# A change to a kernel

A Trainium2 kernel in raw Bass. Each change is traced through the code before it is run; then its result is given, and at the end why.

## The inputs

From the reference program:

~~~python
kernel_name = 'mk_prb_d2_jaxref_r8_0fd839'
~~~

The reference program's inputs, by name, type and shape:

~~~text
L0_attn_x: float32 [8, 512, 128]
L0_attn_W_qkv: float32 [128, 384]
L0_attn_W_proj: float32 [128, 128]
L0_attn_b_proj: float32 [128]
L0_attn_lambda_q1: float32 [4]
L0_attn_lambda_k1: float32 [4]
L0_attn_lambda_q2: float32 [4]
L0_attn_lambda_k2: float32 [4]
L0_attn_subln_w: float32 [8]
L0_ffn_weight: float32 [128, 128]
L0_ffn_bias: float32 [128]
L1_attn_w_qkv: float32 [128, 384]
L1_attn_w_proj: float32 [128, 128]
L1_ffn_k0: bool [256, 512]
L1_ffn_k1: bool [512, 512]
L1_ffn_k2: bool [512, 128]
L1_ffn_s0: float32 []
L1_ffn_s1: float32 []
L1_ffn_s2: float32 []
~~~

## The kernel

This version passes the check below. Parts that the changes do not touch are left out, as marked.

~~~python
from contextlib import ExitStack
import numpy as np
import concourse.bass as bass
from concourse import mybir
ALU = mybir.AluOpType
ACT = mybir.ActivationFunctionType
AX = mybir.AxisListType
F32 = mybir.dt.float32
F32R = mybir.dt.float32r
BF16 = mybir.dt.bfloat16
I32 = mybir.dt.int32
U8 = mybir.dt.uint8
P = 128
NSEQ, N, D = 8, 512, 128
T = N // P
H, HD = 16, 8
UNITS, BODIES = 24, 12
L0_UNITS = 2 * NSEQ
STEPS = 16
PARTS = 3
DQK = (4, 8)
SHIFT_ROW = 96
STACK = SHIFT_ROW + PARTS
SCALE = (4 ** -0.5, 8 ** -0.5)
BOUND = (60.0, 84.0)
NORM_LIMIT = tuple(b * b * (1 - 2.0 ** -6) for b in BOUND)
VW = HD + 1
VHEAD = 2 * VW
VROW = (H - 1) * VHEAD + 32 + 2
FF = 512
NF = FF // P
BLOCK = 32
FP6_MAX = 7.5
SCALE_EPS = 1e-30
EPS = 1e-5
FLT_MAX = float(np.finfo(np.float32).max)
SQUARE_CLAMP = 2e19
LAMBDA_INIT = 0.8 - 0.6 * float(np.exp(-0.3 * 12))
RSQRT_SEED = float(0x5F3759DF)
NEWTON = 3
RSQRT_OPS = 2 + 3 * NEWTON
GEN_USES = H * T + 1
def prep_of(u):
    if u < 14:
        return 0 if u % 2 == 0 else None
    return 1 if u < UNITS - 2 else None
def quantises(u):
    return u == 0 or (u % 2 == 1 and u < 14)
TAKER = dict(x_t="act", v="act", out_t="act", quant_t="act", ff0="act", ff1="act", ff2="act", q="dve", k="dve", q_norm="dve",
# ... lines 50 to 52 left out
    def put(step, *job):
        at[step].append(job)
    kind = prep_of(u) if u < UNITS else None
# ... lines 56 to 111 left out
PROLOGUE_JOBS = ["x_t", "q", "k", "v", "q_norm", "k_norm", "flag"]
def count_jobs(u, taker=None):
    return sum(taker in (None, TAKER[j[0]]) for js in jobs_of(u).values() for j in js)
def jobs_before(B, B0, taker=None):
    first = sum(taker in (None, TAKER[j]) for j in PROLOGUE_JOBS) + sum(count_jobs(u, taker) for u in range(2 * B0))
    return first + (B - B0) * (count_jobs(2 * B0, taker) + count_jobs(2 * B0 + 1, taker))
def jobs_through(B, B0, h, name):
    taker = TAKER[name]
    n = jobs_before(B, B0, taker) + (count_jobs(2 * B0, taker) if h else 0)
    for js in jobs_of(2 * B0 + h).values():
        for j in js:
            n = n + (TAKER[j[0]] == taker)
            if j[0] == name:
                return n
    raise AssertionError(name)
class Jobs:
    def __init__(self, dve, act, sems):
        self.n, self.sems, self.pos, self.made = dict(dve=dve, act=act), sems, 0, dve + act
        self.bank = [None, None]
        self.taken = {}
    def next(self, name):
        taker = TAKER[name[0]]
        got = self.pos % 2, self.made, self.n[taker]
        self.n[taker] = self.n[taker] + 1
        self.made = self.made + 1
        self.bank[self.pos % 2] = self.taken[name[0]] = self.sems[taker], self.n[taker]
        self.pos += 1
        return got
def rows(ap, n):
    return ap.unsqueeze(len(ap.shape)).broadcast_to(list(ap.shape) + [n])
def two_layers(nc, x_in, w_qkv0, w_proj0, b_proj0, lq1, lk1, lq2, lk2, subln, w_ffn0, b_ffn0,
               w_qkv1, w_proj1, k0, k1, k2, s0, s1, s2, rope, out):
    with ExitStack() as ctx:
        def sb(name, shape, dt):
            return ctx.enter_context(nc.sbuf_tensor(name, shape, dt))
        def sem(name):
            return ctx.enter_context(nc.semaphore(name))
        ps_s = ctx.enter_context(nc.psum_tensor("ps_s", [P, 2, 4, N // 2], F32))
        ps_pv = ctx.enter_context(nc.psum_tensor("ps_pv", [P, 2, N], F32))
        ps_misc = ctx.enter_context(nc.psum_tensor("ps_misc", [P, 2, N], F32))
        x_all = sb("x_all", [P, NSEQ, T, D], F32)
        q_stack = sb("q_stack", [P, 2, H, N], BF16)
        k_stack = sb("k_stack", [P, 2, H, N], BF16)
        probs = sb("probs", [P, 2, 2, 4, N // 2], F32)
# ... lines 156 to 163 left out
        qk_f = sb("qk_f", [P, N], F32)
        qk_parts = sb("qk_parts", [P, 2, PARTS, N], BF16)
        qk_sq = sb("qk_sq", [P, 2, N], BF16)
# ... lines 167 to 208 left out
        shift = sb("shift", [H, PARTS, N], BF16)
        ones = sb("ones", [P, 1], F32)
        parts_dram = nc.dram_tensor("parts_dram", [16, 2, 5, P, N], BF16, kind="Internal").ap()
        x_loaded = sem("x_loaded")
        waits_passed = sem("waits_passed")
        w0_loaded = sem("w0_loaded")
        w_loaded = sem("w_loaded")
        pool_made = sem("pool_made")
        ones_made = sem("ones_made")
        pads_made = sem("pads_made")
        act_zeroed = sem("act_zeroed")
        setup_ops = sem("setup_ops")
# ... lines 221 to 223 left out
        split_ops = sem("split_ops")
# ... lines 225 to 231 left out
        bound_ops = sem("bound_ops")
# ... lines 233 to 240 left out
        parts_written = sem("parts_written")
        qk_loaded = [sem("qk_loaded0"), sem("qk_loaded1")]
        shift_ops = sem("shift_ops")
        shift_loaded = sem("shift_loaded")
# ... lines 245 to 248 left out
        LN_OPS = 7 + RSQRT_OPS
        SPLIT_OPS = 5
        ROPE_OPS = 3
        QUANT_OPS, QUANT_SCALE_OPS = 13, 6
        COMBINE_OPS = 7 + RSQRT_OPS
        SHIFT_OPS = 3
        BOUND_OPS = 5
        FF_PARTS = 1 + 2 * NF
        W_DMAS = 19
        SETUP_FOR_PE, SETUP_OPS = 7, 19
        TAKEN = dict(dve=job_taken, act=job_taken_act)
        def wait(eng, s, value):
            if not isinstance(value, int) or value > 0:
                eng.wait_ge(s, value)
        def own_instruction(eng):
            eng.sem_inc(waits_passed, 1)
        def prep_index(B, B0, h):
            return B + 1 if B0 < 7 else 2 * B - 6 + h
        def unit_prep(B, B0, h):
            return B if B0 < 8 else 2 * B - 8 + h
        def next_unit_prep(B, B0, h):
            if h == 0:
                return unit_prep(B, B0, 1)
            return B + 1 if B0 < 7 else 2 * B - 6
        def ff_tiles(B, B0, h, kind):
            if kind in ("x_t", "ff0"):
                return (prep_index(B, B0, h) - 8) * FF_PARTS + (kind == "ff0")
            return (2 * B + h - 15) * FF_PARTS + (1 + NF if kind == "ff1" else FF_PARTS)
        def jobs_at(B, B0):
            return Jobs(jobs_before(B, B0, "dve"), jobs_before(B, B0, "act"), TAKEN)
        def layer_of(u):
            return 0 if u < L0_UNITS else 1
        def bodies(eng, body):
            body(0, 0)
            with eng.Fori(1, 7) as B:
                body(B, 1)
            body(7, 7)
            body(8, 8)
            with eng.Fori(9, 11) as B:
                body(B, 9)
            body(11, 11)
        block = ctx.enter_context(nc.Block())
        @block.sync
        def _(sp):
            x_dram = x_in.rearrange("b (p t) d -> b p (t d)", t=T)
            sp.dma_start(x_all[:, 0], x_dram[0].rearrange("p (t d) -> p t d", t=T)).then_inc(x_loaded, 16)
            sp.dma_start(w0_raw, w_qkv0[:, 0:2 * D]).then_inc(w0_loaded, 16)
            sp.dma_start(w0_v[:], w_qkv0[:, 2 * D:3 * D]).then_inc(w0_loaded, 16)
            sp.dma_start(w1_raw, w_qkv1[:, 0:2 * D]).then_inc(w_loaded, 16)
            sp.dma_start(w1_v[:], w_qkv1[:, 2 * D:3 * D]).then_inc(w_loaded, 16)
            sp.dma_start(wf_raw, w_ffn0).then_inc(w_loaded, 16)
            sp.dma_start(bias[:, 0, :], b_proj0.partition_broadcast(P)).then_inc(w_loaded, 16)
            sp.dma_start(bias[:, 1, :], b_ffn0.partition_broadcast(P)).then_inc(w_loaded, 16)
            for i, v in enumerate((lq1, lk1, lq2, lk2)):
                sp.dma_start(lam_in[:, i, :], v.partition_broadcast(P)).then_inc(w_loaded, 16)
            sp.dma_start(wp0[:], w_proj0).then_inc(w_loaded, 16)
            sp.dma_start(wp1[:], w_proj1).then_inc(w_loaded, 16)
            for i, v in enumerate((s0, s1, s2)):
                sp.dma_start(s_bc[:, i:i + 1], v.partition_broadcast(P)).then_inc(w_loaded, 16)
            sp.dma_start(k0_u8, k0.rearrange("(a p) f -> p a f", p=P)).then_inc(w_loaded, 16)
            sp.dma_start(k1_u8, k1.rearrange("(a p) f -> p a f", p=P)).then_inc(w_loaded, 16)
            sp.dma_start(k2_u8, k2.rearrange("(a p) f -> p a f", p=P)).then_inc(w_loaded, 16)
            sp.dma_start(trig[:], rope.rearrange("c p n -> p c n")).then_inc(w_loaded, 16)
            sp.dma_start(sub_col[:], subln).then_inc(w_loaded, 16)
            def write_parts(p):
                for i in range(2):
                    sp.wait_ge(split_ops, (2 * p + i + 1) * SPLIT_OPS)
                    own_instruction(sp)
                    sp.dma_start(parts_dram[p, i, 0:3].rearrange("a p n -> p a n"), qk_parts[:, i]).then_inc(parts_written, 16)
                sp.dma_start(parts_dram[p, 1, 3:5].rearrange("a p n -> p a n"), qk_parts[:, 1, 0:2]).then_inc(parts_written, 16)
            def load_unit(u, p, layer, h):
                d = DQK[layer]
                sp.wait_ge(parts_written, 48 * (p + 1))
                own_instruction(sp)
                wait(sp, scores_made, (u - 1) * 2 * STEPS)
                if isinstance(u, int) and u < 2:
                    sp.wait_ge(pads_made, 2 * u + 2)
                own_instruction(sp)
                for r in range(3):
                    a, b = r * PARTS * d, (r + 1) * PARTS * d
                    for i, stack, first in ((0, q_stack, 0), (1, k_stack, r)):
                        src = parts_dram[p, i, first:first + 3]
                        if layer == 0:
                            src = src.rearrange("a (d s h) n -> s (a d) (h n)", d=d, s=2)[h]
                        else:
                            src = src.rearrange("a (d h) n -> (a d) (h n)", d=d)
                        sp.dma_start(stack[a:b, h], src.rearrange("r (h n) -> r h n", h=H)).then_inc(qk_loaded[h], 16)
                sp.wait_ge(shift_ops, (u + 1) * SHIFT_OPS)
                own_instruction(sp)
                for i in range(PARTS):
                    sp.dma_start(q_stack[SHIFT_ROW + i:SHIFT_ROW + i + 1, h], shift[:, i, :]).then_inc(shift_loaded, 16)
            write_parts(0)
            load_unit(0, 0, 0, 0)
            for b in range(1, NSEQ):
                sp.dma_start(x_all[:, b], x_dram[b].rearrange("p (t d) -> p t d", t=T)).then_inc(x_loaded, 16)
            load_unit(1, 0, 0, 1)
            with sp.Fori(1, 8) as b:
                write_parts(b)
                load_unit(2 * b, b, 0, 0)
                load_unit(2 * b + 1, b, 0, 1)
            with sp.Fori(8, 12) as B:
                for h in range(2):
                    write_parts(2 * B - 8 + h)
                    load_unit(2 * B + h, 2 * B - 8 + h, 1, h)
        @block.gpsimd
        def _(pool):
            nc.gpsimd.memset(ident[:], 0.0).then_inc(pool_made, 1)
            pool.wait_ge(pool_made, 1)
            nc.gpsimd.affine_select(out=ident[:], in_=ident[:], compare_op=ALU.not_equal, fill=1.0, base=0,
                                    pattern=[[-1, P]], channel_multiplier=1).then_inc(pool_made, 1)
            nc.gpsimd.memset(ones[:], 1.0).then_inc(pool_made, 1)
            nc.gpsimd.memset(v_aug[:], 0.0).then_inc(pool_made, 1)
            nc.gpsimd.memset(norm_ok[:], 0.0).then_inc(pool_made, 1)
            nc.gpsimd.memset(row_max[:], 0.0).then_inc(pool_made, 1)
            nc.gpsimd.memset(probs[:, 1, 0, 0:2, :], 0.0).then_inc(pool_made, 1)
            pool.wait_ge(pool_made, 4)
            for h in range(2):
                own = v_aug[:, h, :, 0:H * VHEAD].rearrange("p t (h e) -> p t h e", h=H)
                nc.gpsimd.memset(own[:, :, :, VHEAD - 1:VHEAD], 1.0).then_inc(ones_made, 1)
            for h in range(2):
                nc.gpsimd.memset(q_stack[:, h].bitcast(F32), 0.0).then_inc(pads_made, 1)
                pool.wait_ge(act_zeroed, h + 1)
                pool.wait_ge(pads_made, 2 * h + 1)
                nc.gpsimd.memset(k_stack[SHIFT_ROW:P, h], 1.0).then_inc(pads_made, 1)
                pool.wait_ge(pads_made, 2 * h + 2)
            def copy_values(u, h, taken):
                pool.wait_ge(job_taken_act, taken)
                wait(pool, pv_made, (u - 1) * 2 * STEPS)
                own_instruction(pool)
                src = v_stage[:].rearrange("p t (h e) -> p t h e", h=H)
                dst = v_aug[:, h, :, 0:H * VHEAD].rearrange("p t (h e) -> p t h e", h=H)[:, :, :, VW:VW + HD]
                nc.gpsimd.tensor_copy(dst, src).then_inc(v_copied, 1)
            def low_part(dst, src, hi, n):
                pool.wait_ge(ff_hi, n)
                nc.gpsimd.tensor_tensor(dst, src, hi.bitcast(F32), ALU.subtract).then_inc(ff_lo, 1)
            def store(v, taken):
                pool.wait_ge(job_taken, taken)
                pool.dma_start(out[v].rearrange("(p t) d -> p t d", t=T), x_all[:, v]).then_inc(stored, 16)
            pool.wait_ge(ones_made, 2)
            copy_values(0, 0, 2)
            def body(B, B0):
                for h in range(2):
                    u = 2 * B0 + h
                    for s in range(STEPS):
                        if s == 1 and u < UNITS - 1:
                            own = h == 0 and u < L0_UNITS
                            if own:
                                taken = 2 if u == 0 else jobs_before(B, B0, "act")
                            elif h == 1:
                                taken = jobs_through(B, B0, 0, "v")
                            else:
                                taken = jobs_before(B, B0, "act")
                            copy_values(2 * B + h + 1, 1 - h, taken)
                        for name in jobs_of(u)[s]:
                            if name[0] == "x_t" and prep_of(u) == 1:
                                low_part(xn_lo[:], xn_t[:], xn_hi[:], ff_tiles(B, B0, h, "x_t") + 1)
                            if name[0] in ("ff0", "ff1"):
                                lo, hi = ((h0_lo, h0_hi), (h1_lo, h1_hi))[name[0] == "ff1"]
                                low_part(lo[:, name[1], :], ff_f[:], hi[:, name[1], :],
                                         ff_tiles(B, B0, h, name[0]) + name[1] + 1)
                            if name[0] == "project" and u > L0_UNITS:
                                store(2 * B + h - 17, jobs_through(B, B0, h, "project"))
            bodies(pool, body)
            store(NSEQ - 1, jobs_before(12, 12, "dve") + count_jobs(UNITS, "dve"))
            pool.wait_ge(stored, 16 * NSEQ)
        @block.scalar
        def _(act):
            act.wait_ge(pool_made, 7)
            for h in range(2):
                for i in range(H // 2):
                    zeros = probs[:, 1, 0, 0:2, :]
                    ins = nc.scalar.copy(k_stack[:, h, 2 * i:2 * i + 2].bitcast(F32), zeros)
                ins.then_inc(act_zeroed, 1)
            def job(jobs, name, B, B0, h):
                bank, made, n = jobs.next(name)
                ps = ps_misc[:, bank, :]
                kind = name[0]
                act.wait_ge(job_made, made + 1)
                if kind == "x_t":
                    if B0 is not None and prep_of(2 * B0 + h) == 1:
                        wait(act, ff_lo, ff_tiles(B, B0, h, kind) + 1 - FF_PARTS)
                        nc.scalar.copy(xn_t[:], ps).then_inc(job_taken_act, 1)
                        act.wait_ge(job_taken_act, n + 1)
                        nc.scalar.copy(xn_hi[:], xn_t[:]).then_inc(ff_hi, 1)
                    else:
                        nc.scalar.copy(xn_t[:], ps).then_inc(job_taken_act, 1)
                elif kind == "v":
                    wait(act, v_copied, 0 if B0 is None else 2 * B + 2 if B0 < 8 else 2 * B + h + 2)
                    nc.scalar.copy(v_stage[:].rearrange("p t d -> p (t d)"), ps).then_inc(job_taken_act, 1)
                elif kind == "out_t":
                    nc.scalar.copy(out_t[:], ps).then_inc(job_taken_act, 1)
                elif kind == "quant_t":
                    nc.scalar.copy(quant_t[:], ps).then_inc(job_taken_act, 1)
                elif kind == "ff2":
                    nc.scalar.mul(ff_out[:], ps, s_bc[:, 2:3]).then_inc(job_taken_act, 1)
                elif kind in ("ff0", "ff1"):
                    i = 0 if kind == "ff0" else 1
                    tile = ff_tiles(B, B0, h, kind) + name[1]
                    act.wait_ge(ff_lo, tile)
                    nc.scalar.activation(ff_f[:], ps, ACT.Relu, scale=s_bc[:, i:i + 1]).then_inc(job_taken_act, 1)
                    act.wait_ge(job_taken_act, n + 1)
                    nc.scalar.copy((h0_hi, h1_hi)[i][:, name[1], :], ff_f[:]).then_inc(ff_hi, 1)
            def run(jobs, names, B, B0, h):
                for name in names:
                    if TAKER[name[0]] == "act":
                        job(jobs, name, B, B0, h)
                    else:
                        jobs.next(name)
            run(Jobs(0, 0, TAKEN), [(name,) for name in PROLOGUE_JOBS], 0, None, 0)
            act.wait_ge(lam_summed, 1)
            nc.scalar.activation(small[:, 4:6], small[:, 2:4], ACT.Exp).then_inc(lam_exped, 1)
            def body(B, B0):
                jobs = jobs_at(B, B0)
                for h in range(2):
                    scale = SCALE[layer_of(2 * B0 + h)]
                    for s in range(STEPS):
                        for half in range(2):
                            k = ((2 * B + h) * STEPS + s) * 2 + half
                            wait(act, pv_made, k - 3)
                            act.wait_ge(scores_made, k + 1)
                            nc.scalar.activation(probs[:, s % 2, half], ps_s[:, half], ACT.Exp,
                                                 scale=scale).then_inc(exps_made, 1)
                        run(jobs, jobs_of(2 * B0 + h)[s], B, B0, h)
            bodies(act, body)
            run(jobs_at(12, 12), [j for js in jobs_of(UNITS).values() for j in js], 12, 12, 0)
        @block.tensor
        def _(pe):
            def transposes(dst, src):
                for t in range(T):
                    ins = nc.tensor.transpose(dst[:, t * P:(t + 1) * P], src(t), ident[:])
                return ins
            def job(jobs, name, B, B0, h):
                def after(kind):
                    pe.wait_ge(*jobs.taken[kind])
                if jobs.pos == 0:
                    wait(pe, job_taken, jobs.n["dve"])
                    wait(pe, job_taken_act, jobs.n["act"])
                elif jobs.bank[jobs.pos % 2]:
                    pe.wait_ge(*jobs.bank[jobs.pos % 2])
                ps = ps_misc[:, jobs.pos % 2, :]
                kind = name[0]
                layer = 0 if B0 is None or 2 * B0 + h < 14 else 1
                if kind == "w_t":
                    pe.wait_ge(w_loaded, 16 * W_DMAS)
                    pe.wait_ge(setup_ops, SETUP_OPS)
                    pe.wait_ge(quant_ops, QUANT_OPS)
                    ins = nc.tensor.transpose(ps[:, 0:P], quant[:, 0:P], ident[:])
                elif kind == "x_t":
                    p = 0 if B0 is None else prep_index(B, B0, h) - (name[-1] == "late")
                    pe.wait_ge(norm_ops, (p + 1) * LN_OPS)
                    ins = transposes(ps, lambda t: xn[:, t, :])
                elif kind in ("q", "k"):
                    after("x_t")
                    w = (w0_qk if layer == 0 else w1_qk)[:, 0 if kind == "q" else 1, :]
                    ins = nc.tensor.matmul(ps, w, xn_t[:], start=True, stop=True)
                elif kind == "v":
                    after("x_t")
                    w = (w0_v if layer == 0 else w1_v)[:]
                    for t in range(T):
                        ins = nc.tensor.matmul(ps[:, t * P:(t + 1) * P], xn_t[:, t * P:(t + 1) * P], w, start=True, stop=True)
                elif kind in ("q_norm", "k_norm"):
                    p = 0 if B0 is None else prep_index(B, B0, h) - (name[-1] == "late")
                    pe.wait_ge(bound_ops, BOUND_OPS * p + (1 if kind == "q_norm" else 2))
                    ins = nc.tensor.matmul(ps[0:32, :], head_sel[:, layer, :], qk_sq[:, 0 if kind == "q_norm" else 1, :],
                                           start=True, stop=True)
                elif kind == "flag":
                    p = 0 if B0 is None else prep_index(B, B0, h) - (name[-1] == "late")
                    pe.wait_ge(bound_ops, BOUND_OPS * p + 4)
                    ins = nc.tensor.matmul(ps[0:1, 0:1], norm_ok[:], ones[:], start=True, stop=True)
                elif kind == "quant_t":
# ... lines 519 to 521 left out
                elif kind == "quant_mm":
                    after("quant_t")
                    if B0 == 0 and h == 0:
                        after("w_t")
                    for t in range(T):
# ... lines 527 to 547 left out
                elif kind == "regroup":
                    G = 2 * (2 * B + h + name[2]) + name[1]
# ... lines 550 to 564 left out
                ins.then_inc(job_made, 1)
            def exact_max(u, p, layer, h, jobs):
                k = PARTS * PARTS * DQK[layer]
                pe.wait_ge(bound_ops, BOUND_OPS * (p + 1))
                own_instruction(pe)
                holds = pe.value_load(flags[0:1, bass.ds(p, 1)] if not isinstance(p, int) else flags[0:1, p:p + 1])
                with pe.If(holds != 32):
                    pe.wait_ge(qk_loaded[h], 48 * (u - h) + 96)
                    pe.wait_ge(job_taken, jobs.n["dve"])
                    pe.wait_ge(job_taken_act, jobs.n["act"])
                    base = GEN_USES * u + 2
                    own_instruction(pe)
                    with pe.Fori(0, H) as j:
                        for t in range(T):
                            pe.wait_ge(gen_taken, base + T * j + t - 1)
                            nc.tensor.matmul(ps_misc[:, t % 2, :], q_stack[0:k, h, j, t * P:(t + 1) * P],
                                             k_stack[0:k, h, j, :], start=True, stop=True).then_inc(gen_made, 1)
                    pe.wait_ge(gen_taken, base + T * H)
                    transposes(ps_misc[:, 0, :], lambda t: row_max[:, t * H:t * H + P]).then_inc(gen_made, 1)
# ... lines 584 to 586 left out
            def pv(B, h, s, half):
                k = ((2 * B + h) * STEPS + s) * 2 + half
                g, c = s // 4, s % 4
                pair, odd = g // 2, g % 2
                first = c == 0 and not odd
                pe.wait_ge(exps_made, k + 1)
                if first and half == 0:
                    wait(pe, pv_taken, 2 * (2 * B + h) + pair - 1)
                if s == 0 and half == 0:
                    pe.wait_ge(v_copied, 2 * B + h + 1)
                for j in range(4):
                    a = (4 * g + j) * VHEAD + (0 if odd else VW)
                    ins = nc.tensor.matmul(ps_pv[32 * j:32 * j + 32, pair, half * (N // 2):(half + 1) * (N // 2)],
                                           v_aug[:, h, c, a:a + 32], probs[:, s % 2, half, j, :],
                                           start=first and half == 0, stop=c == 3 and odd == 1 and half == 1)
                ins.then_inc(pv_made, 1)
            pe.wait_ge(pool_made, 3)
            pe.wait_ge(setup_ops, SETUP_FOR_PE)
            pe.wait_ge(w0_loaded, 32)
            jobs = Jobs(0, 0, TAKEN)
            for name in PROLOGUE_JOBS:
                job(jobs, (name,), 0, None, 0)
            exact_max(0, 0, 0, 0, jobs)
            def scores(B, h, s, half):
                k = ((2 * B + h) * STEPS + s) * 2 + half
                g, c = s // 4, s % 4
                wait(pe, exps_made, k - 1)
                for j in range(4):
                    ins = nc.tensor.matmul(ps_s[:, half, j, :], k_stack[0:STACK, h, 4 * g + j, c * P:(c + 1) * P],
                                           q_stack[0:STACK, h, 4 * g + j, half * (N // 2):(half + 1) * (N // 2)],
                                           start=True, stop=True)
                ins.then_inc(scores_made, 1)
            def body(B, B0):
                jobs = jobs_at(B, B0)
                for h in range(2):
                    u = 2 * B0 + h
                    for s in range(STEPS):
                        if s == 0:
                            pe.wait_ge(qk_loaded[h], 96 * (B + 1))
                            pe.wait_ge(shift_loaded, 48 * (2 * B + h + 1))
                        for half in range(2):
                            scores(B, h, s, half)
# ... lines 629 to 632 left out
                            elif B0 > 0:
                                pv(B - 1, 1, STEPS - 1, half)
                        if s == 12 and u < UNITS - 1:
                            exact_max(2 * B + h + 1, next_unit_prep(B, B0, h), layer_of(u + 1), 1 - h, jobs)
                        for name in jobs_of(u)[s]:
# ... lines 638 to 645 left out
        def _(dve):
            last = []
            def settled():
                if last:
                    dve.wait_ge(*last)
            def rsqrt(v, y, a, b, yi, s, base, n):
                dve.wait_ge(s, base + n)
# ... lines 653 to 664 left out
                return n
            def layer_norm(p, b):
                base = p * LN_OPS
                x = x_all[:, b]
                xc = tmp[:, 0, :].rearrange("p (t d) -> p t d", t=T)
                sq = tmp[:, 1, :].rearrange("p (t d) -> p t d", t=T)
                st = [stat[:, i, 0:T] for i in range(6)]
                settled()
                nc.vector.tensor_reduce(st[0], x, AX.X, ALU.add).then_inc(norm_ops, 1)
                dve.wait_ge(norm_ops, base + 1)
                nc.vector.tensor_scalar(st[1], st[0], 1.0 / D, None, ALU.mult).then_inc(norm_ops, 1)
                dve.wait_ge(norm_ops, base + 2)
                nc.vector.tensor_tensor(xc, x, rows(st[1], D), ALU.subtract).then_inc(norm_ops, 1)
                dve.wait_ge(norm_ops, base + 3)
                nc.vector.tensor_tensor(sq, xc, xc, ALU.mult).then_inc(norm_ops, 1)
                dve.wait_ge(norm_ops, base + 4)
                nc.vector.tensor_reduce(st[0], sq, AX.X, ALU.add).then_inc(norm_ops, 1)
                dve.wait_ge(norm_ops, base + 5)
                nc.vector.tensor_scalar(st[2], st[0], 1.0 / D, EPS, ALU.mult, ALU.add).then_inc(norm_ops, 1)
                n = rsqrt(st[2], st[3], st[4], st[5], stat_i[:, 0:T], norm_ops, base, 6)
                dve.wait_ge(norm_ops, base + n)
                nc.vector.tensor_tensor(xn[:], xc, rows(st[3], D), ALU.mult).then_inc(norm_ops, 1)
                assert n + 1 == LN_OPS
                last[:] = norm_ops, base + LN_OPS
            def quantise(occ, x, F, first=True, second=True):
                base = occ * QUANT_OPS
                nb = F // BLOCK
# ... lines 692 to 696 left out
                def step(ins):
                    ins.then_inc(quant_ops, 1)
                    count[0] += 1
                    last[:] = quant_ops, base + count[0]
                    dve.wait_ge(*last)
                if first:
                    step(nc.vector.tensor_reduce(amax, blk(x), AX.X, ALU.max, apply_absolute_value=True))
                    step(nc.vector.tensor_scalar(sc, amax, 1.0 / FP6_MAX, SCALE_EPS, ALU.mult, ALU.max))
# ... lines 705 to 718 left out
            def combine(occ):
# ... lines 720 to 736 left out
                n += 1
                dve.wait_ge(combine_ops, base + n)
                nc.vector.tensor_tensor(res.rearrange("p (h e) -> p h e", e=HD), o.rearrange("p (h e) -> p h e", e=HD),
                                        rows(st[3], HD), ALU.mult).then_inc(combine_ops, 1)
                assert n + 1 == COMBINE_OPS
                last[:] = combine_ops, base + COMBINE_OPS
            def split(p, i):
                base = (2 * p + i) * SPLIT_OPS
                r = tmp[:, 1, :]
                part = [qk_parts[:, i, a, :] for a in range(PARTS)]
                settled()
                nc.vector.tensor_copy(part[0], qk_f[:]).then_inc(split_ops, 1)
                nc.vector.tensor_tensor(qk_sq[:, i, :], qk_f[:], qk_f[:], ALU.mult).then_inc(bound_ops, 1)
                dve.wait_ge(split_ops, base + 1)
                nc.vector.tensor_tensor(r, qk_f[:], part[0], ALU.subtract).then_inc(split_ops, 1)
                dve.wait_ge(split_ops, base + 2)
                nc.vector.tensor_copy(part[1], r).then_inc(split_ops, 1)
                dve.wait_ge(split_ops, base + 3)
                nc.vector.tensor_tensor(r, r, part[1], ALU.subtract).then_inc(split_ops, 1)
                dve.wait_ge(split_ops, base + 4)
                nc.vector.tensor_copy(part[2], r).then_inc(split_ops, 1)
                last[:] = split_ops, base + SPLIT_OPS
            def job(jobs, name, B, B0, h):
                bank, made, n = jobs.next(name)
                if TAKER[name[0]] == "act":
                    return
                ps = ps_misc[:, bank, :]
                tiles = ps.rearrange("p (t d) -> p t d", t=T)
                kind = name[0]
                u = None if B0 is None else 2 * B0 + h
                layer = 0 if B0 is None or u < 14 else 1
                p = 0 if B0 is None else prep_index(B, B0, h) - (name[-1] == "late")
                dve.wait_ge(job_made, made + 1)
                settled()
                def taken(ins):
                    ins.then_inc(job_taken, 1)
                    last[:] = job_taken, n + 1
                if kind == "w_t":
                    taken(nc.vector.tensor_copy(wf_t[:], ps[:, 0:P]))
                elif kind in ("q", "k"):
                    i = 0 if kind == "q" else 1
                    wait(dve, parts_written, 48 * p)
                    if layer == 0:
                        taken(nc.vector.tensor_copy(qk_f[:], ps))
                    else:
                        base = (2 * (p - 8) + i) * ROPE_OPS
                        a, b = tmp[:, 2, :], tmp[:, 3, :]
                        nc.vector.tensor_tensor(a, ps, trig[:, 0, :], ALU.mult).then_inc(rope_ops, 1)
                        taken(nc.vector.stream_shuffle(b, ps, [(r + H) % 32 for r in range(32)]))
                        dve.wait_ge(job_taken, n + 1)
                        nc.vector.tensor_tensor(b, b, trig[:, 1, :], ALU.mult).then_inc(rope_ops, 1)
                        dve.wait_ge(rope_ops, base + 2)
                        nc.vector.tensor_tensor(qk_f[:], a, b, ALU.add).then_inc(rope_ops, 1)
                        last[:] = rope_ops, base + ROPE_OPS
                    split(p, i)
                elif kind in ("q_norm", "k_norm"):
                    i = 0 if kind == "q_norm" else 1
                    taken(nc.vector.tensor_reduce(norm_max[0:32, i:i + 1], ps[0:32, :], AX.X, ALU.max))
                    if i == 1:
                        dve.wait_ge(job_taken, n + 1)
                        dve.wait_ge(pool_made, 5)
                        nc.vector.tensor_tensor(norm_max[0:32, 0:1], norm_max[0:32, 0:1], norm_max[0:32, 1:2],
                                                ALU.mult).then_inc(bound_ops, 1)
                        dve.wait_ge(bound_ops, BOUND_OPS * p + 3)
                        nc.vector.tensor_scalar(norm_ok[0:32, :], norm_max[0:32, 0:1], NORM_LIMIT[layer], None,
                                                ALU.is_le).then_inc(bound_ops, 1)
                        last[:] = bound_ops, BOUND_OPS * p + 4
                elif kind == "flag":
                    taken(nc.vector.tensor_copy(flag_f[:], ps[0:1, 0:1]))
                    dve.wait_ge(job_taken, n + 1)
                    nc.vector.tensor_copy(flags[0:1, bass.ds(p, 1)] if not isinstance(p, int) else flags[0:1, p:p + 1],
                                          flag_f[:]).then_inc(bound_ops, 1)
                    last[:] = bound_ops, BOUND_OPS * (p + 1)
                elif kind == "quant_mm":
                    b = prep_index(B, B0, h) if h else 0
# ... lines 812 to 819 left out
                elif kind == "regroup":
                    G = 2 * (2 * B + h + name[2]) + name[1]
# ... lines 822 to 834 left out
                elif kind == "project":
                    b = B - 1 if layer_of(u - 1) == 0 else 2 * B + h - 17
                    x = x_all[:, b]
                    taken(nc.vector.tensor_tensor(x, tiles, x, ALU.add))
            def exact_max(u, p, layer, h):
                wait(dve, shift_loaded, 48 * u)
                dve.wait_ge(bound_ops, BOUND_OPS * (p + 1))
                sh = [shift[:, i, :] for i in range(PARTS)]
                settled()
                own_instruction(dve)
                holds = dve.value_load(flags[0:1, bass.ds(p, 1)] if not isinstance(p, int) else flags[0:1, p:p + 1])
                with dve.If(holds != 32):
# ... lines 847 to 853 left out
                    m, r = ps_misc[0:H, 0, :], tmp[0:H, 1, :]
                    nc.vector.tensor_scalar(sh[0], m, -1.0, None, ALU.mult).then_inc(shift_ops, 1)
                    dve.wait_ge(shift_ops, u * SHIFT_OPS + 1)
                    nc.vector.scalar_tensor_tensor(r, m, -1.0, sh[0], ALU.mult, ALU.subtract).then_inc(gen_taken, 1)
                    dve.wait_ge(gen_taken, base + GEN_USES + 2)
                    nc.vector.tensor_copy(sh[1], r).then_inc(shift_ops, 1)
                    dve.wait_ge(shift_ops, u * SHIFT_OPS + 2)
                    nc.vector.tensor_tensor(sh[2], r, sh[1], ALU.subtract).then_inc(shift_ops, 1)
                with dve.Else():
                    half = int(np.array(-BOUND[layer], np.float32).view(np.uint32)) >> 16
                    pair = float(np.array(half << 16 | half, np.uint32).view(np.float32))
                    nc.vector.memset(sh[0].bitcast(F32), pair).then_inc(shift_ops, 1)
                    nc.vector.memset(sh[1].bitcast(F32), 0.0).then_inc(shift_ops, 1)
                    nc.vector.memset(sh[2].bitcast(F32), 0.0).then_inc(shift_ops, 1)
                    dve.sem_inc(gen_taken, GEN_USES)
                last[:] = shift_ops, (u + 1) * SHIFT_OPS
            def take_pair(B, h, g):
                G = 2 * (2 * B + h) + g
                dve.wait_ge(pv_made, 16 * (G + 1))
                settled()
                nc.vector.tensor_copy(pv_sb[:, g, :], ps_pv[:, g, :]).then_inc(pv_taken, 1)
                last[:] = pv_taken, G + 1
            dve.sem_inc(gen_taken, 2)
            done = [0]
            def setup(ins):
                ins.then_inc(setup_ops, 1)
                done[0] += 1
                last[:] = setup_ops, done[0]
            dve.wait_ge(w0_loaded, 32)
            for i in range(2):
                setup(nc.vector.tensor_copy(w0_qk[:, i, :].rearrange("p (d h) -> p d h", h=2 * H),
                                            w0_raw[:, i * D:(i + 1) * D].rearrange("p (h d) -> p d h", h=2 * H)))
            dve.wait_ge(pool_made, 6)
            setup(nc.vector.tensor_reduce(tmp[:, 3, 0:32], ident[:].rearrange("p (d h) -> p h d", h=2 * H), AX.X, ALU.add))
            setup(nc.vector.tensor_reduce(tmp[:, 3, 32:48], ident[:].rearrange("p (d h) -> p h d", h=H), AX.X, ALU.add))
            settled()
            setup(nc.vector.tensor_copy(head_sel[:, 0, :], tmp[:, 3, 0:32]))
            setup(nc.vector.tensor_copy(head_sel[:, 1, 0:16], tmp[:, 3, 32:48]))
            setup(nc.vector.tensor_copy(head_sel[:, 1, 16:32], tmp[:, 3, 32:48]))
            assert done[0] == SETUP_FOR_PE
            dve.wait_ge(x_loaded, 16)
            layer_norm(0, 0)
            jobs = Jobs(0, 0, TAKEN)
            for name in PROLOGUE_JOBS:
                job(jobs, (name,), 0, None, 0)
            exact_max(0, 0, 0, 0)
            settled()
            dve.wait_ge(w_loaded, 16 * W_DMAS)
            for i in range(2):
                setup(nc.vector.tensor_copy(w1_qk[:, i, :].rearrange("p (d h) -> p d h", h=H),
                                            w1_raw[:, i * D:(i + 1) * D].rearrange("p (h d) -> p d h", h=H)))
            settled()
            lam = lam_in[:].rearrange("p (a b) e -> p a b e", b=2)
            setup(nc.vector.tensor_tensor(tmp[:, 0, 0:8].rearrange("p (a e) -> p a e", a=2), lam[:, :, 0, :], lam[:, :, 1, :],
# ... lines 908 to 926 left out
            quantise(1, xn[:].rearrange("p t d -> p (t d)"), N, True, False)
            dve.wait_ge(x_loaded, 16 * NSEQ)
            def body(B, B0):
                jobs = jobs_at(B, B0)
                if B0:
                    last[:] = job_taken, jobs.n["dve"]
                for h in range(2):
                    u = 2 * B0 + h
                    for s in range(STEPS):
                        if s == 0 and u > 0:
                            take_pair(B if h else B - 1, 1 - h, 1)
                        elif s == 8:
                            take_pair(B, h, 0)
                        if s == 12 and u < UNITS - 1:
                            exact_max(2 * B + h + 1, next_unit_prep(B, B0, h), layer_of(u + 1), 1 - h)
                        for name in jobs_of(u)[s]:
                            job(jobs, name, B, B0, h)
                        if s == 1 and u % 2 == 0 and 0 < u <= L0_UNITS:
                            combine(B - 1)
                        if s == 2 and u == 0:
# ... lines 947 to 957 left out
def rope_table():
    inv_freq = (1.0 / np.float32(10000.0) ** (np.arange(0, HD, 2, dtype=np.float32) / np.float32(HD))).astype(np.float32)
    token = (np.arange(P)[None, :] * T + np.arange(T)[:, None]).reshape(-1).astype(np.float32)
    angle = (token[None, :] * inv_freq[:, None]).astype(np.float32).astype(np.float64)
    table = np.stack([np.cos(angle), np.sin(angle)]).astype(np.float32)
    table = np.repeat(table, 2 * H, axis=1)
    even = np.arange(P) // H % 2 == 0
    table[1, even] = -table[1, even]
    return np.ascontiguousarray(table)
_INS = ['L0_attn_x', 'L0_attn_W_qkv', 'L0_attn_W_proj', 'L0_attn_b_proj', 'L0_attn_lambda_q1', 'L0_attn_lambda_k1',
        'L0_attn_lambda_q2', 'L0_attn_lambda_k2', 'L0_attn_subln_w', 'L0_ffn_weight', 'L0_ffn_bias', 'L1_attn_w_qkv',
        'L1_attn_w_proj', 'L1_ffn_k0', 'L1_ffn_k1', 'L1_ffn_k2', 'L1_ffn_s0', 'L1_ffn_s1', 'L1_ffn_s2', 'rope']
def kernel(**inputs):
# ... lines 971 to 975 left out
    given['L0_attn_subln_w'] = _np.tile(_np.asarray(given['L0_attn_subln_w']), H).reshape(P, 1)
# ... lines 977 to 980 left out
    for name in _INS:
        a = _np.ascontiguousarray(given[name])
        arrays[f"in_{name}_dram"] = a
        args.append(nc.dram_tensor(f"in_{name}_dram", a.shape, _mybir.dt.from_np(a.dtype), kind="ExternalInput").ap())
    out = nc.dram_tensor("out_0_dram", (NSEQ, N, D), _mybir.dt.float32, kind="ExternalOutput").ap()
# ... lines 986 to 989 left out
~~~

## The check

Each version is built for the chip and then run in the instruction-level simulator with its race detector on. The run must end, and the outputs must be finite and agree with the reference within bounds. A version can fail by a data race, a semaphore race, a deadlock, NaN or inf, wrong values, a read of memory that it has not written, or a refusal by the build. The simulator fills memory that was never written with NaN and refuses most reads of bytes that still belong to an earlier tile. The race detector takes semaphore waits and drains, with what follows from them, as order. Queue order serves between TensorE's matmuls and transposes, except in the row-tile case below; on another engine it does not order a compute instruction's write after an earlier compute instruction's read, whatever the distance. It also counts as data races, when nothing orders them, two engines on one PSUM bank and 32-partition quadrant, reads included; two matmuls from different row tiles of one tiling mode into one bank and quadrant; and two Pool instructions in which different Q7 cores both read or both write the same 16 partitions, the cores being counted from each operand's start partition. A wait on an engine's compute instruction covers its earlier compute instructions. Most reads of SBUF or PSUM bytes last written under another tensor's name are refused, padding included.

## Change 1, to the kernel above

~~~diff
--- before.py
+++ after.py
@@ -310,45 +310,58 @@
             sp.dma_start(k2_u8, k2.rearrange("(a p) f -> p a f", p=P)).then_inc(w_loaded, 16)
             sp.dma_start(trig[:], rope.rearrange("c p n -> p c n")).then_inc(w_loaded, 16)
             sp.dma_start(sub_col[:], subln).then_inc(w_loaded, 16)
-            def write_parts(p):
-                for i in range(2):
-                    sp.wait_ge(split_ops, (2 * p + i + 1) * SPLIT_OPS)
-                    own_instruction(sp)
-                    sp.dma_start(parts_dram[p, i, 0:3].rearrange("a p n -> p a n"), qk_parts[:, i]).then_inc(parts_written, 16)
-                sp.dma_start(parts_dram[p, 1, 3:5].rearrange("a p n -> p a n"), qk_parts[:, 1, 0:2]).then_inc(parts_written, 16)
+            def write_parts(p, i):
+                sp.wait_ge(split_ops, (2 * p + i + 1) * SPLIT_OPS)
+                own_instruction(sp)
+                sp.dma_start(parts_dram[p, i, 0:3].rearrange("a p n -> p a n"), qk_parts[:, i]).then_inc(parts_written, 16)
+                if i == 1:
+                    sp.dma_start(parts_dram[p, 1, 3:5].rearrange("a p n -> p a n"),
+                                 qk_parts[:, 1, 0:2]).then_inc(parts_written, 16)
+            def load_stack(p, layer, h, i):
+                d = DQK[layer]
+                sp.wait_ge(parts_written, 48 * p + (48 if i else 16))
+                own_instruction(sp)
+                for r in range(3):
+                    a, b = r * PARTS * d, (r + 1) * PARTS * d
+                    first = r if i else 0
+                    src = parts_dram[p, i, first:first + 3]
+                    if layer == 0:
+                        src = src.rearrange("a (d s h) n -> s (a d) (h n)", d=d, s=2)[h]
+                    else:
+                        src = src.rearrange("a (d h) n -> (a d) (h n)", d=d)
+                    sp.dma_start((k_stack if i else q_stack)[a:b, h],
+                                 src.rearrange("r (h n) -> r h n", h=H)).then_inc(qk_loaded[h], 16)
+            def load_shift(u, h):
+                sp.wait_ge(shift_ops, (u + 1) * SHIFT_OPS)
+                own_instruction(sp)
+                for i in range(PARTS):
+                    sp.dma_start(q_stack[SHIFT_ROW + i:SHIFT_ROW + i + 1, h], shift[:, i, :]).then_inc(shift_loaded, 16)
             def load_unit(u, p, layer, h):
-                d = DQK[layer]
-                sp.wait_ge(parts_written, 48 * (p + 1))
-                own_instruction(sp)
                 wait(sp, scores_made, (u - 1) * 2 * STEPS)
                 if isinstance(u, int) and u < 2:
                     sp.wait_ge(pads_made, 2 * u + 2)
                 own_instruction(sp)
-                for r in range(3):
-                    a, b = r * PARTS * d, (r + 1) * PARTS * d
-                    for i, stack, first in ((0, q_stack, 0), (1, k_stack, r)):
-                        src = parts_dram[p, i, first:first + 3]
-                        if layer == 0:
-                            src = src.rearrange("a (d s h) n -> s (a d) (h n)", d=d, s=2)[h]
-                        else:
-                            src = src.rearrange("a (d h) n -> (a d) (h n)", d=d)
-                        sp.dma_start(stack[a:b, h], src.rearrange("r (h n) -> r h n", h=H)).then_inc(qk_loaded[h], 16)
-                sp.wait_ge(shift_ops, (u + 1) * SHIFT_OPS)
-                own_instruction(sp)
-                for i in range(PARTS):
-                    sp.dma_start(q_stack[SHIFT_ROW + i:SHIFT_ROW + i + 1, h], shift[:, i, :]).then_inc(shift_loaded, 16)
-            write_parts(0)
-            load_unit(0, 0, 0, 0)
+                load_stack(p, layer, h, 0)
+                load_stack(p, layer, h, 1)
+                load_shift(u, h)
+            write_parts(0, 0)
+            sp.wait_ge(pads_made, 2)
+            load_stack(0, 0, 0, 0)
+            write_parts(0, 1)
+            load_stack(0, 0, 0, 1)
+            load_shift(0, 0)
             for b in range(1, NSEQ):
                 sp.dma_start(x_all[:, b], x_dram[b].rearrange("p (t d) -> p t d", t=T)).then_inc(x_loaded, 16)
             load_unit(1, 0, 0, 1)
             with sp.Fori(1, 8) as b:
-                write_parts(b)
+                write_parts(b, 0)
+                write_parts(b, 1)
                 load_unit(2 * b, b, 0, 0)
                 load_unit(2 * b + 1, b, 0, 1)
             with sp.Fori(8, 12) as B:
                 for h in range(2):
-                    write_parts(2 * B - 8 + h)
+                    write_parts(2 * B - 8 + h, 0)
+                    write_parts(2 * B - 8 + h, 1)
                     load_unit(2 * B + h, 2 * B - 8 + h, 1, h)
         @block.gpsimd
         def _(pool):
@@ -357,11 +370,11 @@
             nc.gpsimd.affine_select(out=ident[:], in_=ident[:], compare_op=ALU.not_equal, fill=1.0, base=0,
                                     pattern=[[-1, P]], channel_multiplier=1).then_inc(pool_made, 1)
             nc.gpsimd.memset(ones[:], 1.0).then_inc(pool_made, 1)
+            nc.gpsimd.memset(probs[:, 1, 0, 0:2, :], 0.0).then_inc(pool_made, 1)
             nc.gpsimd.memset(v_aug[:], 0.0).then_inc(pool_made, 1)
             nc.gpsimd.memset(norm_ok[:], 0.0).then_inc(pool_made, 1)
             nc.gpsimd.memset(row_max[:], 0.0).then_inc(pool_made, 1)
-            nc.gpsimd.memset(probs[:, 1, 0, 0:2, :], 0.0).then_inc(pool_made, 1)
-            pool.wait_ge(pool_made, 4)
+            pool.wait_ge(pool_made, 5)
             for h in range(2):
                 own = v_aug[:, h, :, 0:H * VHEAD].rearrange("p t (h e) -> p t h e", h=H)
                 nc.gpsimd.memset(own[:, :, :, VHEAD - 1:VHEAD], 1.0).then_inc(ones_made, 1)
@@ -413,7 +426,7 @@
             pool.wait_ge(stored, 16 * NSEQ)
         @block.scalar
         def _(act):
-            act.wait_ge(pool_made, 7)
+            act.wait_ge(pool_made, 4)
             for h in range(2):
                 for i in range(H // 2):
                     zeros = probs[:, 1, 0, 0:2, :]
@@ -499,6 +512,9 @@
                     ins = transposes(ps, lambda t: xn[:, t, :])
                 elif kind in ("q", "k"):
                     after("x_t")
+                    if B0 is None and kind == "q":
+                        pe.wait_ge(setup_ops, SETUP_FOR_PE)
+                        pe.wait_ge(w0_loaded, 32)
                     w = (w0_qk if layer == 0 else w1_qk)[:, 0 if kind == "q" else 1, :]
                     ins = nc.tensor.matmul(ps, w, xn_t[:], start=True, stop=True)
                 elif kind == "v":
@@ -601,8 +617,6 @@
                                            start=first and half == 0, stop=c == 3 and odd == 1 and half == 1)
                 ins.then_inc(pv_made, 1)
             pe.wait_ge(pool_made, 3)
-            pe.wait_ge(setup_ops, SETUP_FOR_PE)
-            pe.wait_ge(w0_loaded, 32)
             jobs = Jobs(0, 0, TAKEN)
             for name in PROLOGUE_JOBS:
                 job(jobs, (name,), 0, None, 0)
@@ -746,7 +760,6 @@
                 part = [qk_parts[:, i, a, :] for a in range(PARTS)]
                 settled()
                 nc.vector.tensor_copy(part[0], qk_f[:]).then_inc(split_ops, 1)
-                nc.vector.tensor_tensor(qk_sq[:, i, :], qk_f[:], qk_f[:], ALU.mult).then_inc(bound_ops, 1)
                 dve.wait_ge(split_ops, base + 1)
                 nc.vector.tensor_tensor(r, qk_f[:], part[0], ALU.subtract).then_inc(split_ops, 1)
                 dve.wait_ge(split_ops, base + 2)
@@ -755,7 +768,8 @@
                 nc.vector.tensor_tensor(r, r, part[1], ALU.subtract).then_inc(split_ops, 1)
                 dve.wait_ge(split_ops, base + 4)
                 nc.vector.tensor_copy(part[2], r).then_inc(split_ops, 1)
-                last[:] = split_ops, base + SPLIT_OPS
+                nc.vector.tensor_tensor(qk_sq[:, i, :], qk_f[:], qk_f[:], ALU.mult).then_inc(bound_ops, 1)
+                last[:] = bound_ops, BOUND_OPS * p + i + 1
             def job(jobs, name, B, B0, h):
                 bank, made, n = jobs.next(name)
                 if TAKER[name[0]] == "act":
@@ -794,7 +808,7 @@
                     taken(nc.vector.tensor_reduce(norm_max[0:32, i:i + 1], ps[0:32, :], AX.X, ALU.max))
                     if i == 1:
                         dve.wait_ge(job_taken, n + 1)
-                        dve.wait_ge(pool_made, 5)
+                        dve.wait_ge(pool_made, 6)
                         nc.vector.tensor_tensor(norm_max[0:32, 0:1], norm_max[0:32, 0:1], norm_max[0:32, 1:2],
                                                 ALU.mult).then_inc(bound_ops, 1)
                         dve.wait_ge(bound_ops, BOUND_OPS * p + 3)
@@ -879,11 +893,13 @@
                 ins.then_inc(setup_ops, 1)
                 done[0] += 1
                 last[:] = setup_ops, done[0]
+            dve.wait_ge(x_loaded, 16)
+            layer_norm(0, 0)
             dve.wait_ge(w0_loaded, 32)
             for i in range(2):
                 setup(nc.vector.tensor_copy(w0_qk[:, i, :].rearrange("p (d h) -> p d h", h=2 * H),
                                             w0_raw[:, i * D:(i + 1) * D].rearrange("p (h d) -> p d h", h=2 * H)))
-            dve.wait_ge(pool_made, 6)
+            dve.wait_ge(pool_made, 2)
             setup(nc.vector.tensor_reduce(tmp[:, 3, 0:32], ident[:].rearrange("p (d h) -> p h d", h=2 * H), AX.X, ALU.add))
             setup(nc.vector.tensor_reduce(tmp[:, 3, 32:48], ident[:].rearrange("p (d h) -> p h d", h=H), AX.X, ALU.add))
             settled()
@@ -891,8 +907,6 @@
             setup(nc.vector.tensor_copy(head_sel[:, 1, 0:16], tmp[:, 3, 32:48]))
             setup(nc.vector.tensor_copy(head_sel[:, 1, 16:32], tmp[:, 3, 32:48]))
             assert done[0] == SETUP_FOR_PE
-            dve.wait_ge(x_loaded, 16)
-            layer_norm(0, 0)
             jobs = Jobs(0, 0, TAKEN)
             for name in PROLOGUE_JOBS:
                 job(jobs, (name,), 0, None, 0)
~~~

### Trace

1. Hunks in order.
- SP: `write_parts` is split by `i`, and `load_unit` becomes `load_stack` twice plus `load_shift`. It touches `parts_written`, `parts_dram`, `q_stack`, `k_stack`, `qk_loaded`, `shift_loaded` and `pads_made`. The first unit is interleaved by hand.
- Pool: the `probs` memset moves from seventh to fourth in `pool_made`, and the Pool wait goes from 4 to 5.
- Scalar: the wait goes from 7 to 4.
- PE: the `setup_ops` and `w0_loaded` waits move from before the prologue into its `q` job.
- DVE `split`: the `qk_sq` product moves last, and `last` becomes `bound_ops`.
- DVE `k_norm`: `pool_made` goes from 5 to 6.
- DVE setup: `layer_norm(0, 0)` moves ahead of the setup copies, and `pool_made` goes from 6 to 2.

2. Pool counts. The new order is ident 1, affine 2, ones 3, probs 4, `v_aug` 5, `norm_ok` 6, `row_max` 7. Scalar reads `probs[:, 1, 0, 0:2, :]` after 4, which is its memset. The ones columns in `v_aug` are written after 5. DVE reads `ident` after 2 and writes `norm_ok[0:32]` after 6. Each number names the right memset.

3. Does any reader of `row_max` lose its order? DVE formerly waited for 6, which was `row_max`; it now waits only for 6, which is `norm_ok`. `row_max` is used in the `holds != 32` branch. PE enters that work after `pe.wait_ge(qk_loaded[h], ...)`, those loads follow `sp.wait_ge(pads_made, 2)`, and the pads memsets stand after `row_max` on Pool. DVE lines of that branch are left out, but its data comes from PE matmuls, so the chain covers `row_max` provided DVE waits for `gen_made` there, as its reading of them requires.

4. DVE setup. `layer_norm` writes `tmp[:, 0]`, `tmp[:, 1]`, `stat`, `stat_i` and `xn`. The setup writes `w0_qk`, `tmp[:, 3, 0:48]` and `head_sel`. These are disjoint. `settled()` before the `head_sel` copies waits for setup 4, which covers both reductions and the earlier norm. The first take has `last` at setup 7. PE reads `xn` after `norm_ops` reaches LN_OPS. Nothing is left open here.

5. PE prologue. `x_t` needs `ident` (`pool_made` 3) and `xn` (`norm_ops`). The `q` job then waits for `setup_ops` 7 and `w0_loaded` 32 before `w0_qk`. `k`, `v` (`w0_v`) and `q_norm` (`head_sel`) come later on the same queue. `w0_loaded` is used at 32, the total of its two DMAs.

6. `split`. Is `bound_ops` still counted as `q`=1, `k`=2? For p=0 the `q` product gives 1, the `k` product gives 2, and `k_norm` gives 3 and 4, `flag` 5. `last` becomes 5p+i+1, hence 1 and 2. A wait on this last product covers the preceding `part[2]` copy, so the next write of `qk_f` or `tmp` is ordered after its readers. `qk_sq` is read by PE at 5p+1 or 5p+2, and the DVE has taken the previous norm result before it rewrites the operand.

7. SP, first unit. `write_parts(0, 0)` issues one DMA, and `parts_written` can reach at most 16. `load_stack(0, 0, 0, 0)` waits for 48*0+16 = 16, all from that DMA. `pads_made` 2 precedes both stacks' first rows. `write_parts(0, 1)` then issues two DMAs, and `load_stack(..., 1)` waits for 48, the full total. `load_unit(1, 0, 0, 1)` waits for 16 and 48 after SP has already passed 48. `pads_made` 4 covers the second half's pads. This part is exact.

8. SP, loop trip b=1. The lines are `write_parts(b, 0)`, `write_parts(b, 1)`, `load_unit(2 * b, b, 0, 0)`. The start value is 48. `write_parts(1, 0)` waits for `split_ops` 15 and issues DMA A into `parts_dram[1, 0, 0:3]`. `write_parts(1, 1)` waits for `split_ops` 20 and issues DMA B and DMA C. `load_unit` then waits for `scores_made` 32 and calls `load_stack(..., 0)`, whose wait is `sp.wait_ge(parts_written, 48 * p + (48 if i else 16))`, that is 64. Three DMAs, up to 48 increments, are outstanding. Can B or C help to reach 64 while A is incomplete? As the Trainium skill states on DMA semaphores, each engine posts its own increment, and two in-flight DMAs sharing one semaphore can pass an intermediate value before the first has landed. Being issued from one queue does not order their completion.

9. Does something else order A before B is issued? B's only gate is `split_ops` 20. The DVE's `k` job waits `wait(dve, parts_written, 48 * p)` = 48, the previous prep's total, not A's. `scores_made` 32 concerns unit 0, whose data is prep 0. `pads_made` is not waited for, since u=2. `own_instruction` only increments `waits_passed`. So no edge from A's completion reaches the SP wait. The old code waited for 48*(p+1)=96, all three DMAs.

10. Consequence. The wait for 64 can be met by different increments, from A, B or C. Behind it, `src = parts_dram[1, 0, 0:3]` is read into `q_stack` while A may still be writing. The DRAM read is unordered for the same reason, but the fault is located at the semaphore wait. A middle trip b=4 waits for 208 with totals up to 240, and the last prep, p=15, waits for 736 with up to 768; both have the same shape. The second load of each trip, after SP has passed 48*(p+1), is ordered.

11. Other SP semaphores. `qk_loaded[h]` still gains 96 per unit, and PE waits for 96*(B+1); loads of unit u+2 wait for unit u's scores first. `shift_loaded` still gains 48 per unit, with no intermediate wait. The `x_loaded` wait for 16 on DVE precedes the issue of the second `x_all` DMA, which stands behind `load_unit`'s prologue waits on the splits.

12. Weighing. The Pool renumbering, the moved setup and the `split` tail hold. The intermediate wait in `load_stack` for `i == 0` with three DMAs in flight is structural on every loop trip from b=1. It fits a semaphore race first; the companion data race on `parts_dram` is second. Wrong values are less likely to be reported before either. The forecast is a failure by semaphore race.

Verdict before the run: it fails with a semaphore race (chance of passing: 7 in 100).

### Result

The version failed with a semaphore race.

~~~text
SemaphoreRace: SP (I-168) waits for semaphore $129 parts_written >= 64, which can be met by SP (I-138) (incremented it to 64) and also by SP (I-154) (incremented it to 96): on hardware the wait may pass after either.
~~~

## Trying a fix

Steps 8 to 10 already found this fault: `load_stack` waits for `parts_written` >= 64 at b=1, where I-138 may supply the count and so may I-154, which reaches 96. A repair can wait for all three DMAs on loop trips and keep 16 for the prologue, where the later writes are issued behind that wait.

~~~diff
--- before.py
+++ after.py
@@ -320,5 +320,5 @@
             def load_stack(p, layer, h, i):
                 d = DQK[layer]
-                sp.wait_ge(parts_written, 48 * p + (48 if i else 16))
+                sp.wait_ge(parts_written, 48 * p + (16 if isinstance(p, int) and i == 0 else 48))
                 own_instruction(sp)
                 for r in range(3):
~~~

Loop values of `p` are not Python integers, so both stacks wait for 48 * (p + 1), the full total, and the next prep's writes are issued behind that wait. Only p = 0 keeps 16, and its two later DMAs follow SP's first wait for 16. The `k` job's wait for 48 * p again counts increments that SP has passed. The remaining risk is a second fault in the moved setup or the `split` tail, in part hidden by left-out lines. Chance of passing: 87 in 100.

The patched version passed the check.

The patched version passed, so the lowered wait was the one fault that the check met. It was not run on a chip. The patch cures it: each loop load waits for everything issued on `parts_written`. It gives up the early q load on loop trips, and keeps it in the prologue. The wait for all three DMAs is one repair and not the only one: a semaphore for the q writes alone would also let the load wait for a full total. The printed code shows no second place to mend. The moved setup, the Pool order and the `split` tail passed only together.

## Why change 1 failed

The Trainium skill's DMA page gives the rule: each SDMA engine posts its own increment, completion is not FIFO per issuing engine, and an intermediate count of a shared semaphore does not tell which bytes have landed. Before the change, `load_unit` waited for `48 * (p + 1)`, the total of everything issued. On a chip, `src = parts_dram[p, i, first:first + 3]` could be read while the q write is incomplete. Each `p` has its own slice of `parts_dram`, so `q_stack` would receive whatever bytes that slice held before the write.

The trace in hindsight. The forecast of a semaphore race was right, and steps 8 and 9 decided it. The values 208 of 240 and 736 of 768 recount correctly.

Step 11 is false in "stands behind `load_unit`'s prologue waits on the splits": the first unit no longer calls `load_unit`. The second `x_all` DMA follows the written-out `write_parts`, `load_stack` and `load_shift(0, 0)`.

Step 10 is false in "The second load of each trip, after SP has passed 48*(p+1), is ordered" for the loop `sp.Fori(8, 12)`. There the second `load_unit` has its own `p` and its own two `write_parts` calls before it, so its first wait has the same fault, as the step's own example p=15 shows. The sentence holds for the loop `sp.Fori(1, 8)`, where both loads share `b`.

Step 3 rested partly on left-out DVE lines of the `holds != 32` branch. The companion DRAM race of step 10 is closed in the patched version, whose loop wait covers all the writes. Its pass also supports the Pool renumbering, the moved setup and the `split` tail under the check.

To carry over. When a wait on a DMA semaphore is lowered to an intermediate count, list every DMA on that semaphore that may already have been issued when the wait is passed. The count is sound if it equals their full total, or if the DMAs beyond it were issued only after an earlier wait for the counted ones. So a value that holds in an interleaved prologue can fail in a loop that issues all the writes first.
